# A change to a kernel

A Trainium2 kernel in raw Bass. Each change is traced through the code before it is run; then its result is given, and at the end why.

## The inputs

From the reference program:

~~~python
kernel_name = 'mk_conv_attn_hybrid_d2_conv_nchw512_r4_58bc52'
~~~

The reference program's inputs, by name, type and shape:

~~~text
x: float32 [16, 128, 32, 32]
L0_conv_W1: float32 [8, 8, 16]
L0_conv_W2: float32 [8, 16, 8]
L0_conv_M1: float32 [8, 8]
L0_conv_M2: float32 [8, 8]
L1_attn_W_qkv: float32 [128, 512]
L1_attn_W_out: float32 [256, 128]
L1_attn_b_out: float32 [128]
L1_ffn_w1: float32 [8, 128, 256]
L1_ffn_b1: float32 [8, 256]
L1_ffn_w2: float32 [8, 256, 128]
L1_ffn_b2: float32 [8, 128]
L1_ffn_wg: float32 [128, 8]
L1_ffn_bg: float32 [8]
~~~

## The kernel

This version passes the check below. Parts that the changes do not touch are left out, as marked.

~~~python
from contextlib import ExitStack
import numpy as np
import concourse.bass as bass
from concourse import mybir
F32 = mybir.dt.float32
BF16 = mybir.dt.bfloat16
F32R = mybir.dt.float32r
I32 = mybir.dt.int32
ALU = mybir.AluOpType
ACT = mybir.ActivationFunctionType
AX = mybir.AxisListType
P = 128
IMAGES = 16
SIDE = 32
TOK = SIDE * SIDE
TILES = TOK // P
BANK = 512
HALVES = TOK // BANK
HEADS, DH = 8, 16
GROUP = 4
GROUPS = HEADS // GROUP
SPLITS = 8
CP_SPLIT = P // SPLITS
HID = P // 16
NORM_GROUP = 4
# ... lines 26 to 33 stand in the diff
X_BUFS = 4
STEPS = HEADS * TILES
UNITS = STEPS // 2
GROUP_ROWS = GROUP * TILES
ALL_TOK = IMAGES * TOK
# ... lines 39 to 52 left out
AT_TURN_X = (0, 2)
AT_MAX1 = 1
AT_TURN_O3 = 4
AT_BACK_O = (6, 8)
# ... lines 57 to 64 stand in the diff
AT_TURN_O = (48, 50, 52)
AT_VZ = (54, 56, 58, 60)
AT_DISPATCH = 62
LAG = 2
AT_GAP = 62
AT_PICK = (54, 55, 56, 57, 58, 59, 60)
AT_GATES = 63
AT_AFFINE = 49
AT_HIGH_W = (26, 28)
AT_BIAS = 32
DCT_X = (0, 0, 1, -1, 0, 3, 0, 2)
DCT_Y = (0, 1, 0, -1, 3, 0, 2, 0)
def side_order():
    order = {}
    first = [("turn_x", 0, 0), ("turn_x", 0, 1), ("back_n", 0, 0), ("back_n", 0, 1),
             ("q", 0, 0), ("q", 0, 1), ("k", 0, 0), ("k", 0, 1)]
    for key in first:
        order[key] = len(order)
    for it in range(-1, IMAGES + 1):
        steps = [(AT_MAX1, "max", it, 1), (AT_TURN_O3, "turn_o", it - 1, 3), (AT_MAX0, "max", it + 1, 0),
                 (AT_LOGITS, "logits", it - 1, 0), (AT_DISPATCH, "dispatch", it - 1, 0)]
        if it == IMAGES - 1:
            steps.append((AT_BIAS, "bias", 0, 0))
        steps += [(s, "turn_x", it + 2, c) for c, s in enumerate(AT_TURN_X)]
        steps += [(s, "back_o", it - 1, c) for c, s in enumerate(AT_BACK_O)]
# ... lines 90 to 96 stand in the diff
        for _, kind, j, part in sorted(steps):
            if 0 <= j < IMAGES:
                order[kind, j, part] = len(order)
    return order
def shape_constants():
    def basis(freq):
        r = np.cos(np.pi * freq * (np.arange(SIDE) + 0.5) / SIDE) / np.sqrt(SIDE)
        return r * np.sqrt(2.0) if freq != 0 else r
    c = {}
    dct = np.zeros((P, SIDE, SIDE), np.float32)
    for i, (u, v) in enumerate(zip(DCT_X, DCT_Y)):
        dct[i * CP_SPLIT:(i + 1) * CP_SPLIT] = np.outer(basis(u), basis(v)).astype(np.float32)
    c["dct"] = dct.reshape(P, TOK)
    c["dct_sum"] = dct.astype(np.float64).sum((1, 2)).astype(np.float32).reshape(P, 1)
    ch = np.arange(P)
    c["ident"] = np.eye(P, dtype=np.float32)
    c["group_mean"] = (ch[:, None] // NORM_GROUP == ch[None] // NORM_GROUP).astype(np.float32) / NORM_GROUP
    c["all_mean"] = np.full((P, P), 1.0 / P, np.float32)
    member = (ch[:, None] // CP_SPLIT == np.arange(SPLITS)[None]).astype(np.float32)
    c["split_mean"] = member / CP_SPLIT
# ... lines 117 to 125 stand in the diff
    c["token"] = ((np.arange(TILES)[None] * P + ch[:, None]) * TOP).astype(np.float32)
    c["block"] = np.tile(np.arange(BLOCKS, dtype=np.float32), (P, 1))
    c["starts"] = np.tile((np.arange(MAX_BLOCKS + 1) * SLOTS).astype(np.float32), (P, 1))
    fill = np.zeros((EXPERTS + SPARE, SLOTS, ROW), np.float32)
    spare_row = ALL_TOK * TOP + np.arange((EXPERTS + SPARE) * SLOTS, dtype=np.int32)
    fill[:, :, INDEX_COL] = spare_row.view(np.float32).reshape(EXPERTS + SPARE, SLOTS)
    c["fill"] = fill
    return {k: np.ascontiguousarray(v, dtype=np.float32) for k, v in c.items()}
def build(nc, a, out):
    nc.disable_value_cache = True
    side_at = side_order()
    with ExitStack() as ctx:
        def sb(name, shape, dt=F32):
            return ctx.enter_context(nc.sbuf_tensor(name, shape, dt))
        def sem(name):
            return ctx.enter_context(nc.semaphore(name))
        dct_sum = sb("dct_sum", [P, 1])
# ... lines 143 to 149 stand in the diff
        m1_t = sb("m1_t", [SPLITS, SPLITS])
        m2_t = sb("m2_t", [SPLITS, SPLITS])
        wq = sb("wq", [P, P])
        wk = sb("wk", [P, P])
        wvz = sb("wvz", [P, 2 * P])
        wo1 = sb("wo1", [P, P])
# ... lines 156 to 194 left out
        q_parts = sb("q_parts", [P, 3, TOK], BF16)
        k_parts = sb("k_parts", [P, 3, TOK], BF16)
        big = sb("big", [P, 4 * HEADS * TOK // 2], F32R)
        BIG_Q = HEADS * TOK // 2
        def stack(n):
            return big[0:STACK, n * BIG_Q:(n + 1) * BIG_Q].bitcast(BF16).rearrange("p (h t) -> p h t", h=HEADS)
        q_stack = (stack(0), stack(2))
        k_stack = (stack(1), stack(3))
# ... lines 203 to 207 left out
        W_BUFS = 3
        w_buf = [big_part(W_COLS) for _ in range(W_BUFS)]
        x_high = [big_part(SLOTS) for _ in range(2)]
        x_low = [big_part(SLOTS) for _ in range(2)]
# ... lines 212 to 218 stand in the diff
            taken[0] += cols
            assert taken[0] <= REGION_COLS
            return region[:, taken[0] - cols:taken[0]]
        probs_flat = part(4 * TOK)
        probs = probs_flat.rearrange("p (u i t) -> p u i t", u=2, i=GROUP)
        dct, dot_out = probs_flat[:, 0:TOK], probs_flat[:, TOK:2 * TOK]
        x_flat = part(X_BUFS * TOK)
        x_buf = [x_flat[:, n * TOK:(n + 1) * TOK] for n in range(X_BUFS)]
        w_in_raw = x_flat[:, 0:2 * TOK]
        x_tok = part(TOK).rearrange("p (t c) -> p t c", c=P)
        n2_row = part(TILES * ROW).rearrange("p (t c) -> p t c", c=ROW)
        w_out_raw = part(2 * TOK)
# ... lines 231 to 237 stand in the diff
        on_tok = on_flat.rearrange("p (t c) -> p t c", c=P)
        group_mean, wt_t, wo2 = (on_flat[:, n * P:(n + 1) * P] for n in range(3))
        all_mean, before = (on_flat[:, n * P:(n + 1) * P] for n in (3, 4))
        w1_blocks = on_flat[:, 5 * P:5 * P + SPLITS * HID]
        w2_blocks = on_flat[0:SPLITS * HID, 6 * P:7 * P]
        on_ch = part(TOK)
        t2 = part(TOK)
        taken[0] = 0
        XS_BUFS, YR_BUFS = 8, 3
        xs = [part(SUB * ROW).rearrange("p (j c) -> p j c", c=ROW) for _ in range(XS_BUFS)]
        y_sb = [part(SLOTS) for _ in range(2)]
        y_row = [part(SLOTS).rearrange("p (j c) -> p j c", c=P) for _ in range(YR_BUFS)]
        C_BUFS, T2_FROM = 3, 8
        y_pair = [part(2 * TOK).rearrange("p (t k c) -> p t k c", k=TOP, c=P) for _ in range(C_BUFS)]
        y_sum = [part(TOK) for _ in range(2)]
        result = [part(TOK) for _ in range(C_BUFS)]
        T2_BUFS = 12
        t2_in = [big_part(TOK).bitcast(F32) for _ in range(6)] + [part(TOK) for _ in range(T2_BUFS - 6)]
        ps = ctx.enter_context(nc.psum_tensor("ps", [P, 8, BANK], F32))
        M_BANK, O_BANK, SIDE_BANK = 4, 6, 7
        T_BANK, F_BANK, S_BANK, Y_BANK = 0, 2, 6, 7
        side = ps[:, SIDE_BANK, :]
        side_tiles = side.rearrange("p (t c) -> p t c", c=P)
        def dram(name, shape, dt=F32):
            return nc.dram_tensor(name, shape, dt, kind="Internal").ap()
        q_rows = dram("q_rows", (PAIRS, P, TOK), BF16)
# ... lines 264 to 270 left out
        x_in = [sem(f"x_in{n}") for n in range(X_BUFS)]
# ... lines 272 to 286 left out
        side_ready = sem("side_ready")
        side_free = sem("side_free")
# ... lines 289 to 301 left out
        shift_in = sem("shift_in")
        score_ready = sem("score_ready")
        exp_done = sem("exp_done")
# ... lines 305 to 310 stand in the diff
        picks_done = sem("picks_done")
        gates_done = sem("gates_done")
        gap_exp = sem("gap_exp")
# ... lines 314 to 334 left out
        pair_in = [sem(f"pair_in{n}") for n in range(C_BUFS)]
# ... lines 336 to 338 left out
        t2_in_done = sem("t2_in_done")
        t2_late = sem("t2_late")
        stored = [sem(f"stored{n}") for n in range(C_BUFS)]
# ... lines 342 to 348 stand in the diff
                  (w_gate[:, :], "w_gate"),
                  (region0[:, :], "region0"), (token[:, :], "token"), (block_no[:, :], "block"),
                  (starts[:, :], "starts"),
# ... lines 352 to 357 left out
        X_ORDER = list(range(X_BUFS, IMAGES)) + list(range(X_BUFS))
        def x_loads(k):
            return 16 * (IMAGES // X_BUFS) if k < X_BUFS else 16 * (IMAGES // X_BUFS + k // X_BUFS)
        block = ctx.enter_context(nc.Block())
        @block.sync
        def _(sp):
            sp.dma_start(dct, a["dct"]).then_inc(dct_in, 16)
            for tile, name in consts:
                src = a[name]
                if name == "b_gate":
                    src = src.unsqueeze(0).broadcast_to([P, TILES, EXPERTS])
                sp.dma_start(tile, src).then_inc(const_in, 16)
            def rows_to_dram(k):
# ... lines 371 to 374 left out
                sp.dma_start(q_rows[0:3].rearrange("s p t -> p s t"),
                             q_parts[:, 0:1, :].broadcast_to([P, 3, TOK])).then_inc(rows_out, 16)
                sp.dma_start(q_rows[3:5].rearrange("s p t -> p s t"),
                             q_parts[:, 1:2, :].broadcast_to([P, 2, TOK])).then_inc(rows_out, 16)
# ... lines 379 to 403 left out
            for it in range(-1, IMAGES + 1):
# ... lines 405 to 414 left out
                if it == IMAGES - 1:
                    sp.wait_ge(side_free, side_at["vz", IMAGES - 1, 3] + 1)
# ... lines 417 to 425 left out
                if 1 <= it:
                    sp.wait_ge(side_free, side_at["out", it - 1, 1] + 1)
                    sp.dma_start(t2_dram[it - 1], t2).then_inc(t2_saved, 16)
                    if it + 3 < IMAGES:
                        sp.dma_start(x_buf[(it + 3) % X_BUFS], a["x"][it + 3]).then_inc(x_in[(it + 3) % X_BUFS], 16)
# ... lines 431 to 441 left out
            for b in range(BLOCKS):
# ... lines 443 to 452 left out
                if T2_FROM <= b < T2_FROM + T2_BUFS:
# ... lines 454 to 457 left out
            for k in range(IMAGES):
                if k >= C_BUFS:
                    sp.wait_ge(summed, k - C_BUFS + 1)
# ... lines 461 to 467 stand in the diff
        def _(pool):
            links = [0]
            def link(ins):
                links[0] += 1
                ins.then_inc(pool_chain, 1)
                pool.wait_ge(pool_chain, links[0])
            pool.memset(minus_half[:, :], -0.5).then_inc(setup_pool, 1)
            for n in range(2):
                link(pool.memset(v_aug[n], 0.0))
# ... lines 477 to 482 stand in the diff
            link(pool.memset(n2_row[:, :, P:ROW], 0.0))
            pool.sem_inc(setup_pool, 1)
            pool.wait_ge(setup_dve, 3)
            pool.tensor_tensor(se[:, 4, :], se[:, 3, :], minus_half[:, :], ALU.pow).then_inc(setup_pool, 1)
            def normalise(tok, n):
                v = norm_v[:, n]
                even, odd, s_even, s_odd = (norm6[:, n, :, c] for c in (1, 4, 2, 5))
                pool.tensor_tensor(v[:, 0, :], even, odd, ALU.add)
                pool.tensor_tensor(v[:, 1, :], even, odd, ALU.subtract)
                link(pool.tensor_tensor(v[:, 2, :], s_even, s_odd, ALU.add))
                pool.tensor_scalar(v[:, 3, :], v[:, 0, :], 0.5, None, ALU.mult)
                link(pool.tensor_tensor(v[:, 4, :], v[:, 1, :], v[:, 1, :], ALU.mult))
                link(pool.tensor_scalar(v[:, 5, :], v[:, 4, :], P / 4.0, None, ALU.mult))
                link(pool.tensor_tensor(v[:, 5, :], v[:, 5, :], v[:, 2, :], ALU.add))
                link(pool.tensor_scalar(v[:, 6, :], v[:, 5, :], 1.0 / P, 1e-5, ALU.mult, ALU.add))
                link(pool.tensor_tensor(v[:, 7, :], v[:, 6, :], minus_half[:, 0:TILES], ALU.pow))
                if n:
                    pool.sem_inc(rs2_done, 1)
                link(pool.tensor_tensor(tok, tok, v[:, 3, :].unsqueeze(2).broadcast_to([P, TILES, P]), ALU.subtract))
                return pool.tensor_tensor(tok, tok, v[:, 7, :].unsqueeze(2).broadcast_to([P, TILES, P]), ALU.mult)
# ... lines 503 to 505 left out
            def split(k, n):
                full, parts = ((q_f, q_parts), (k_f, k_parts))[n]
                pool.wait_ge(side_free, side_at[("q", "k")[n], k, 1] + 1)
                if k:
                    pool.wait_ge(rows_out, k * ROWS_INC)
                link(pool.tensor_copy(parts[:, 0, :], full))
                link(pool.tensor_tensor(full, full, parts[:, 0, :], ALU.subtract))
                link(pool.tensor_copy(parts[:, 1, :], full))
                pool.tensor_tensor(parts[:, 2, :], full, parts[:, 1, :], ALU.subtract).then_inc(qk_split, 1)
            def normalise2(k):
                pool.wait_ge(bn2_done, k + 1)
                normalise(n2_row[:, :, 0:P], 1).then_inc(n2_done, 1)
# ... lines 518 to 523 stand in the diff
                    pool.tensor_copy(n2_row[:, :, GATE_COL], gate_v[:, 5, :])
                else:
                    pool.tensor_tensor(n2_row[:, :, GATE_COL], gate_v[:, 3, :], gate_v[:, 5, :], ALU.mult)
                link(pool.tensor_scalar(n2_row[:, :, INDEX_COL].bitcast(I32), token[:, :], float(k * TOK * TOP + n), None,
                                        ALU.add))
# ... lines 529 to 533 left out
            def slots(k):
                pool.wait_ge(place_done, k + 1)
                link(pool.tensor_tensor(picked[:, :, :], pick[:, :, :],
                                        place[:, :].unsqueeze(1).broadcast_to([P, TOP, TILES * EXPERTS]), ALU.mult))
                each = picked[:, :, :].rearrange("p n (t e) -> p (n t) e", e=EXPERTS)
                four = tree[:, :].rearrange("p (r e) -> p r e", e=4)
                link(pool.tensor_tensor(four, each[:, :, 0:4], each[:, :, 4:8], ALU.add))
                link(pool.tensor_tensor(four[:, :, 0:2], four[:, :, 0:2], four[:, :, 2:4], ALU.add))
                link(pool.tensor_tensor(four[:, :, 0], four[:, :, 0], four[:, :, 1], ALU.add))
                link(pool.tensor_copy(slot[:, :], four[:, :, 0]))
# ... lines 544 to 547 left out
                pool.wait_ge(sent[0], (k + 1) * SENT_INC)
                tag(k, 1)
                send(1)
            norm1(0)
# ... lines 552 to 557 stand in the diff
                    slots(it - 2)
                if it + 2 < IMAGES:
                    split(it + 2, 0)
                if 0 <= it - 2:
# ... lines 562 to 567 stand in the diff
                        pool.tensor_tensor(w_parts[:, :, at + FF:at + 2 * FF], raw.rearrange("p (e c) -> p e c", c=FF),
                                           w_parts[:, :, at:at + FF].bitcast(F32), ALU.subtract).then_inc(w_low, 1)
                        pool.wait_ge(w_low, n + 1)
                if 0 <= it - 1 < IMAGES:
# ... lines 572 to 579 left out
            for k in range(IMAGES):
                pool.wait_ge(pair_in[k % C_BUFS], (k // C_BUFS + 1) * 16)
                if k >= 2:
                    pool.wait_ge(sum_turned, k - 1)
                pool.tensor_tensor(y_sum[k % 2].rearrange("p (t c) -> p t c", c=P), y_pair[k % C_BUFS][:, :, 0, :],
                                   y_pair[k % C_BUFS][:, :, 1, :], ALU.add).then_inc(summed, 1)
        @block.tensor
        def _(pe):
# ... lines 588 to 607 left out
            def turn_x(k, c):
                if c == 0:
                    pe.wait_ge(x1_done, k + 1)
                pe.wait_ge(side_free, side_at["turn_x", k, c])
                for t in range(4):
                    at = c * BANK + t * P
                    mm = pe.transpose(side_tiles[:, t, :], x_buf[k % X_BUFS][:, at:at + P], ident[:, :])
                mm.then_inc(side_ready, 1)
            def back_n(k, c):
                pe.wait_ge(n1_done, k + 1)
                pe.wait_ge(side_free, side_at["back_n", k, c])
                for t in range(4):
                    mm = pe.transpose(side_tiles[:, t, :], x_tok[:, 4 * c + t, :], ident[:, :])
                mm.then_inc(side_ready, 1)
            def project(kind, k, c, w):
                pe.wait_ge(side_free, side_at[kind, k, c])
                pe.matmul(side, w[:, :], norm_ch[k % 2][:, c * BANK:(c + 1) * BANK], start=True,
# ... lines 625 to 635 stand in the diff
                    pe.wait_ge(stack_in[k % 2][h // GROUP], (k // 2 + 1) * STACK_INC)
                for c in range(HALVES):
                    unit = k * 2 * STEPS + 2 * n + c
                    if unit >= 2:
                        pe.wait_ge(max_done, unit - 1)
                    pe.matmul(ps[:, M_BANK + c, :], q_stack[k % 2][0:SHIFT_ROW, h, t * P:(t + 1) * P],
                              k_stack[k % 2][0:SHIFT_ROW, h, c * BANK:(c + 1) * BANK], start=True,
                              stop=True).then_inc(full_ready, 1)
            def turn_maxima(k, g):
                pe.wait_ge(max_joined, 2 * k + g + 1)
                pe.wait_ge(side_free, side_at["max", k, g])
                pe.matmul(ps[0:GROUP_ROWS, SIDE_BANK, 0:P], row_max[:, g * GROUP_ROWS:(g + 1) * GROUP_ROWS], ident[:, :],
                          start=True, stop=True).then_inc(side_ready, 1)
            def scores(k, s):
# ... lines 650 to 652 left out
                for i in range(2):
                    h = g * GROUP + 2 * p + i
                    mm = pe.matmul(ps[:, 2 * (s % 2) + i, :], k_stack[k % 2][:, h, t * P:(t + 1) * P],
                                   q_stack[k % 2][:, h, c * BANK:(c + 1) * BANK], start=True, stop=True)
                mm.then_inc(score_ready, 1)
            def values(k, u):
                g, c, t = u // 16, u // 8 % 2, u % TILES
                if u == 0:
                    pe.wait_ge(side_free, side_at["vz", k, 3] + 1)
                if t == 0 and 4 * k + u // TILES:
                    pe.wait_ge(o_copied, 4 * k + u // TILES)
                for r in range(GROUP):
                    mm = pe.matmul(ps[32 * r:32 * r + 32, O_BANK, :], v_aug[k % 2][:, t, g * GROUP + r, :],
                                   probs[:, u % 2, r, :], start=(t == 0), stop=(t == TILES - 1))
                mm.then_inc(value_done, 1)
            def turn_o(k, n):
                pe.wait_ge(o_copied, 4 * k + n + 1)
                pe.wait_ge(side_free, side_at["turn_o", k, n])
                for t in range(4):
                    mm = pe.transpose(side_tiles[:, t, :], o_sb[n][:, t * P:(t + 1) * P], ident[:, :])
                mm.then_inc(side_ready, 1)
            def back_o(k, c):
                pe.wait_ge(side_free, side_at["back_o", k, c])
# ... lines 676 to 693 stand in the diff
                for t in range(4):
                    at = c * BANK + t * P
                    mm = pe.transpose(side_tiles[:, t, :], t2[:, at:at + P], ident[:, :])
                mm.then_inc(side_ready, 1)
            def gate_logits(k):
                pe.wait_ge(side_free, side_at["logits", k, 0])
                for t in range(TILES):
                    mm = pe.matmul(ps[:, SIDE_BANK, t * EXPERTS:(t + 1) * EXPERTS], t2[:, t * P:(t + 1) * P], gate_c[:, :],
                                   start=True, stop=True)
                mm.then_inc(side_ready, 1)
            def hidden_bias():
                pe.wait_ge(w_raw_in, 32)
                pe.wait_ge(side_free, side_at["bias", 0, 0])
                for e in range(EXPERTS):
                    for f in range(FT):
                        n = e * FT + f
                        mm = pe.matmul(ps[:, SIDE_BANK, e:e + 1], w_out_raw[:, n * P:(n + 1) * P], b1[:, n:n + 1],
                                       start=(f == 0), stop=(f == FT - 1))
                mm.then_inc(side_ready, 1)
            def dispatch(k):
                cols = (TILES + 1) * EXPERTS
                pe.wait_ge(chosen_done, k + 1)
                pe.wait_ge(side_free, side_at["dispatch", k, 0])
                pe.matmul(ps[:, SIDE_BANK, 0:cols], before_bf[:, :], chosen[:, 0:cols], start=True, stop=False)
                for d in range(1, TILES + 1):
                    mm = pe.matmul(ps[:, SIDE_BANK, d * EXPERTS:cols], ones_bf[:, :], chosen[:, 0:cols - d * EXPERTS],
                                   start=False, stop=(d == TILES))
                mm.then_inc(side_ready, 1)
# ... lines 722 to 731 left out
            for it in range(-1, IMAGES + 1):
                here, nxt, prep, post = 0 <= it < IMAGES, it + 1 < IMAGES, it + 2 < IMAGES, it >= 1
                for s in range(STEPS):
                    if here:
                        pe.wait_ge(exp_done, it * STEPS + s + 1)
                    if here and s + 2 < STEPS:
# ... lines 738 to 742 left out
                    if here and s % 2:
                        values(it, s // 2)
                    if prep and s in AT_TURN_X:
                        turn_x(it + 2, AT_TURN_X.index(s))
                    if here and s == AT_MAX1:
                        turn_maxima(it, 1)
                    if post and s == AT_TURN_O3:
                        turn_o(it - 1, 3)
                    if post and s in AT_BACK_O:
                        back_o(it - 1, AT_BACK_O.index(s))
                    if prep and s in AT_BACK_N:
                        back_n(it + 2, AT_BACK_N.index(s))
                    if prep and s in AT_Q:
                        project("q", it + 2, AT_Q.index(s), wq)
# ... lines 757 to 764 stand in the diff
                        turn_maxima(it + 1, 0)
                    if it == IMAGES - 1 and s == AT_BIAS:
                        hidden_bias()
                    if post and s in AT_TURN_T2:
                        turn_t2(it - 1, AT_TURN_T2.index(s))
                    if post and s == AT_LOGITS:
                        gate_logits(it - 1)
                    if here and s in AT_TURN_O:
                        turn_o(it, AT_TURN_O.index(s))
                    if nxt and s in AT_VZ:
                        values_and_z(it + 1, AT_VZ.index(s))
                    if post and s == AT_DISPATCH:
                        dispatch(it - 1)
            def turn_block(b):
# ... lines 779 to 781 left out
                for j in range(SUB):
                    mm = pe.transpose(ps[:, T_BANK + b % 2, j * P:(j + 1) * P], xs[b % XS_BUFS][:, j, 0:P], ident[:, :])
                mm.then_inc(turned, 1)
# ... lines 785 to 796 left out
            def second(b):
                if b >= 1:
                    pe.wait_ge(y_done, b)
                for f in range(FT):
                    pe.wait_ge(h_done, b * FT + f + 1)
                    mm = three_passes(ps[:, S_BANK, :], w_buf[b % W_BUFS], W2H + f * P, W2L + f * P,
                                      h_high[b % 2][f], h_low[b % 2][f], f == 0, f == FT - 1)
                mm.then_inc(second_done, 1)
            def turn_y(b):
# ... lines 806 to 808 left out
                for j in range(SUB):
                    mm = pe.transpose(ps[:, Y_BANK, j * P:(j + 1) * P], y_sb[b % 2][:, j * P:(j + 1) * P], ident[:, :])
                mm.then_inc(y_turned, 1)
# ... lines 812 to 823 left out
            for k in range(IMAGES):
# ... lines 825 to 829 left out
                for t in range(TILES):
                    mm = pe.transpose(ps[:, 2 * (k % 2) + t // 4, (t % 4) * P:(t % 4 + 1) * P],
                                      y_sum[k % 2][:, t * P:(t + 1) * P], ident[:, :])
                mm.then_inc(sum_turned, 1)
        @block.scalar
        def _(act):
            for n, k in enumerate(X_ORDER):
                if n >= X_BUFS:
                    act.wait_ge(stats_done, n - X_BUFS + 1)
                act.dma_start(x_buf[k % X_BUFS], a["x"][k]).then_inc(x_in[k % X_BUFS], 16)
# ... lines 840 to 843 left out
            def affine(k):
                act.wait_ge(x_in[k % X_BUFS], x_loads(k))
                act.activation(x_buf[k % X_BUFS], x_buf[k % X_BUFS], ACT.Identity, scale=slope[:, k:k + 1],
                               bias=offset[:, k:k + 1]).then_inc(x1_done, 1)
            def x_out(k, c):
                if c == 0 and k:
                    act.wait_ge(side_ready, side_at["back_n", k - 1, 1] + 1)
                act.wait_ge(side_ready, side_at["turn_x", k, c] + 1)
                act.activation(x_tok[:, 4 * c:4 * c + 4, :], side_tiles, ACT.Copy).then_inc(side_free, 1)
            def norm_out(k, c):
                act.wait_ge(side_ready, side_at["back_n", k, c] + 1)
                act.activation(norm_ch[k % 2][:, c * BANK:(c + 1) * BANK], side, ACT.Copy).then_inc(side_free, 1)
            def projected(kind, k, c, dst):
                act.wait_ge(side_ready, side_at[kind, k, c] + 1)
                if c == 0 and k:
                    act.wait_ge(qk_split, 2 * k)
# ... lines 860 to 869 stand in the diff
            def t2_out(k, c):
                if c == 0 and k:
                    act.wait_ge(sent[1], k * SENT_INC)
                act.wait_ge(side_ready, side_at["turn_t2", k, c] + 1)
                act.activation(n2_row[:, 4 * c:4 * c + 4, 0:P], side_tiles, ACT.Copy).then_inc(side_free, 1)
# ... lines 875 to 877 left out
            def weights(k, s):
# ... lines 879 to 882 left out
                act.activation(probs[:, u % 2, 2 * p:2 * p + 2, :], ps[:, 2 * (s % 2):2 * (s % 2) + 2, :], ACT.Exp,
                               scale=DH ** -0.5).then_inc(exp_done, 1)
            def copy_o(k, n):
                act.wait_ge(value_done, k * UNITS + (n + 1) * TILES)
                if k:
                    act.wait_ge(side_ready, side_at["turn_o", k - 1, n] + 1)
                act.activation(o_sb[n], ps[:, O_BANK, :], ACT.Copy).then_inc(o_copied, 1)
            act.wait_ge(setup_done, 1)
            affine(0)
            for c in range(HALVES):
                x_out(0, c)
            affine(1)
            for c in range(HALVES):
# ... lines 896 to 900 left out
            for it in range(-1, IMAGES + 1):
                here, nxt, prep, post = 0 <= it < IMAGES, it + 1 < IMAGES, it + 2 < IMAGES, it >= 1
                for s in range(STEPS):
# ... lines 904 to 909 left out
                    if it == IMAGES - 1 and s in AT_HIGH_W:
                        n = AT_HIGH_W.index(s)
                        act.wait_ge(w_raw_in, 32)
                        at, raw = ((W1H, w_in_raw), (W2H, w_out_raw))[n]
                        act.activation(w_parts[:, :, at:at + FF], raw.rearrange("p (e c) -> p e c", c=FF),
                                       ACT.Copy).then_inc(w_high, 1)
# ... lines 916 to 933 left out
            def high(b):
# ... lines 935 to 937 left out
                act.activation(x_high[b % 2], ps[:, T_BANK + b % 2, :], ACT.Copy).then_inc(x_high_done, 1)
# ... lines 939 to 961 left out
            for k in range(IMAGES):
                act.wait_ge(result_done, k + 1)
                act.dma_start(out[k], result[k % C_BUFS]).then_inc(stored[k % C_BUFS], 16)
            for n in range(C_BUFS):
                act.wait_ge(stored[n], ((IMAGES - 1 - n) // C_BUFS + 1) * 16)
        @block.vector
        def _(dve):
            dve.wait_ge(dct_in, 16)
            for done, k in enumerate(X_ORDER):
                raw = x_buf[k % X_BUFS]
                dve.wait_ge(x_in[k % X_BUFS], (done // X_BUFS + 1) * 16)
# ... lines 973 to 989 left out
            def link(ins):
                links[0] += 1
                ins.then_inc(setup_chain, 1)
                dve.wait_ge(setup_chain, links[0])
            dve.tensor_copy(se[:, 0, :], moments[:, :, 0]).then_inc(setup_dve, 1)
            dve.wait_ge(setup_pe, 1)
            link(dve.tensor_copy(offset[:, :], ps[:, 0, 0:IMAGES]))
            link(dve.tensor_tensor(se[:, 1, :], se[:, 0, :], offset[:, :], ALU.subtract))
            link(dve.tensor_tensor(se[:, 1, :], se[:, 1, :], se[:, 1, :], ALU.mult))
            dve.tensor_tensor(se[:, 2, :], se[:, 1, :], moments[:, :, 1], ALU.add).then_inc(setup_dve, 1)
            dve.wait_ge(setup_pe, 2)
            dve.tensor_scalar(se[:, 3, :], ps[:, 1, 0:IMAGES], 1e-5, None, ALU.add).then_inc(setup_dve, 1)
            dve.wait_ge(setup_dve, 3)
            link(dve.tensor_scalar(se[:, 1, :], offset[:, :], dct_sum[:, 0:1], None, ALU.mult))
            link(dve.tensor_tensor(se[:, 1, :], stats[:, :, 12], se[:, 1, :], ALU.subtract))
            dve.wait_ge(setup_pool, 3)
            dve.tensor_tensor(se[:, 5, :], se[:, 1, :], se[:, 4, :], ALU.mult).then_inc(setup_dve, 1)
# ... lines 1007 to 1013 left out
            link(dve.tensor_scalar(se[0:SPLITS, 10, :], se[0:SPLITS, 10, :], 1.0, None, ALU.add))
            dve.reciprocal(se[0:SPLITS, 9, :], se[0:SPLITS, 10, :]).then_inc(setup_dve, 1)
            dve.wait_ge(setup_act, 2)
            link(dve.tensor_scalar(se[:, 11, :], se[:, 11, :], 1.0, None, ALU.add))
            link(dve.reciprocal(se[:, 11, :], se[:, 11, :]))
            dve.wait_ge(setup_pe, 8)
            link(dve.tensor_tensor(se[:, 1, :], se[:, 11, :], ps[:, 7, 0:IMAGES], ALU.mult))
            link(dve.tensor_tensor(se[:, 2, :], se[:, 1, :], se[:, 4, :], ALU.mult))
# ... lines 1022 to 1028 stand in the diff
            link(dve.tensor_copy(base[:, :], region0[:, :]))
            dve.sem_inc(setup_done, 1)
            chain = [0]
            def then(ins):
# ... lines 1033 to 1035 left out
            def moments_of(tok, n, half, filling, done):
                dve.wait_ge(side_free, filling + 1)
# ... lines 1038 to 1041 left out
            def maximum(k, n):
                for c in range(HALVES):
                    dve.wait_ge(full_ready, k * 2 * STEPS + 2 * n + c + 1)
                    dve.tensor_reduce(half_max[:, c, n:n + 1], ps[:, M_BANK + c, :], AX.X, ALU.max).then_inc(max_done, 1)
            def join(k, g):
                at = slice(g * GROUP_ROWS, (g + 1) * GROUP_ROWS)
                dve.wait_ge(max_done, k * 2 * STEPS + (g + 1) * STEPS)
                dve.tensor_tensor(row_max[:, at], half_max[:, 0, at], half_max[:, 1, at], ALU.max).then_inc(max_joined, 1)
            def shift(k, g):
                turned_max = ps[0:GROUP_ROWS, SIDE_BANK, 0:P]
                dve.wait_ge(side_ready, side_at["max", k, g] + 1)
                if 2 * k + g:
                    dve.wait_ge(shift_in, (2 * k + g) * SHIFT_INC)
                then(dve.tensor_scalar(max_parts[:, 0, :], turned_max, -1.0, None, ALU.mult))
                then(dve.scalar_tensor_tensor(max_rest[:, :], turned_max, -1.0, max_parts[:, 0, :], ALU.mult, ALU.subtract))
                dve.sem_inc(side_free, 1)
# ... lines 1058 to 1060 left out
            def scale_o(k, n):
                g, c = divmod(n, 2)
                by_head = side_tiles.rearrange("p t (r w) -> p t r w", w=32)
                dve.wait_ge(side_ready, side_at["turn_o", k, n] + 1)
                if k and n == 0:
                    dve.wait_ge(side_ready, side_at["back_o", k - 1, 1] + 1)
                then(dve.reciprocal(o_recip[:, :, :], by_head[:, :, :, DH]))
                dve.tensor_tensor(on_tok.rearrange("p t (h d) -> p t h d", d=DH)[:, 4 * c:4 * c + 4, g * GROUP:(g + 1) * GROUP, :],
# ... lines 1069 to 1079 stand in the diff
            def by_expert(ap):
                return ap.rearrange("p (t e) -> p t e", e=EXPERTS)
            def wide(ap):
                return ap.unsqueeze(2).broadcast_to([P, TILES, EXPERTS])
            logits, is_best, score, rest_l = (gate[:, n, :] for n in range(4))
            best, top, gap = (gate_v[:, n, :] for n in range(3))
            def logits_out(k):
                dve.wait_ge(side_ready, side_at["logits", k, 0] + 1)
                dve.wait_ge(rs2_done, k + 1)
                then(dve.tensor_tensor(by_expert(logits), by_expert(ps[:, SIDE_BANK, 0:TILES * EXPERTS]),
                                       wide(norm_v[:, 1, 7, :]), ALU.mult))
                dve.sem_inc(side_free, 1)
            def choose(k, step):
                if step == 0:
                    then(dve.tensor_tensor(logits, logits, b_gate[:, :], ALU.add))
                    then(dve.tensor_reduce(best, by_expert(logits), AX.X, ALU.max))
                elif step in (1, 4):
                    src, value = (logits, best) if step == 1 else (rest_l, gap)
                    then(dve.tensor_tensor(by_expert(is_best), by_expert(src), wide(value), ALU.is_equal))
                    then(dve.tensor_tensor(score, is_best, rank[:, :], ALU.mult))
                elif step in (2, 5):
                    n = (2, 5).index(step)
# ... lines 1102 to 1104 left out
                    then(dve.tensor_tensor(by_expert(pick[:, n, :]), by_expert(rank[:, :]), wide(top), ALU.is_equal))
# ... lines 1106 to 1118 left out
            def bias_out():
                dve.wait_ge(side_ready, side_at["bias", 0, 0] + 1)
                then(dve.tensor_tensor(bias_tab[:, :, 2], b2_t[:, :], ps[:, SIDE_BANK, 0:EXPERTS], ALU.add))
                dve.sem_inc(bias_done, 1)
                dve.sem_inc(side_free, 1)
            def places(k):
                dve.wait_ge(side_ready, side_at["dispatch", k, 0] + 1)
                if k:
                    dve.wait_ge(slots_done, k)
                then(dve.tensor_tensor(place[:, :].rearrange("p (t e) -> p t e", e=EXPERTS),
                                       ps[:, SIDE_BANK, 0:TILES * EXPERTS].rearrange("p (t e) -> p t e", e=EXPERTS),
                                       base[:, :].unsqueeze(1).broadcast_to([P, TILES, EXPERTS]), ALU.add))
                then(dve.tensor_tensor(base[:, :], base[:, :],
                                       ps[:, SIDE_BANK, TILES * EXPERTS:(TILES + 1) * EXPERTS], ALU.add))
                dve.sem_inc(place_done, 1)
                dve.sem_inc(side_free, 1)
            for c in range(HALVES):
                moments_of(x_tok, 0, c, side_at["turn_x", 0, c], bn1_done)
            for it in range(-1, IMAGES + 1):
                here, nxt, prep, post = 0 <= it < IMAGES, it + 1 < IMAGES, it + 2 < IMAGES, it >= 1
                if here:
                    join(it, 1)
                for s in range(STEPS):
                    if nxt:
                        maximum(it + 1, s)
                    if here and s == AT_MAX1:
                        shift(it, 1)
                    if prep and s - 2 * LAG in AT_TURN_X:
                        c = AT_TURN_X.index(s - 2 * LAG)
                        if c == 0:
                            dve.wait_ge(n1_done, it + 2)
# ... lines 1150 to 1155 stand in the diff
                    if nxt and s == STEPS // 2 - 1:
                        join(it + 1, 0)
                    if nxt and s == AT_MAX0:
                        shift(it + 1, 0)
                    if it == IMAGES - 1 and s == AT_BIAS:
                        bias_out()
                    if post and s - 2 * LAG in AT_TURN_T2:
                        c = AT_TURN_T2.index(s - 2 * LAG)
                        if c == 0 and it >= 2:
                            dve.wait_ge(n2_done, it - 1)
                        moments_of(n2_row, 1, c, side_at["turn_t2", it - 1, c], bn2_done)
                    if post and s == AT_LOGITS:
                        logits_out(it - 1)
                    if post and s in AT_PICK:
                        choose(it - 1, AT_PICK.index(s))
                    if here and s in AT_TURN_O:
                        scale_o(it, AT_TURN_O.index(s))
                    if post and s == AT_DISPATCH:
                        places(it - 1)
                    if post and s == AT_GATES:
# ... lines 1176 to 1180 left out
            then(dve.tensor_tensor(count_cmp[:, :, :], column(0).unsqueeze(2).broadcast_to([P, EXPERTS, MAX_BLOCKS + 1]),
# ... lines 1182 to 1197 left out
            dve.tensor_scalar(table_i[:, 0, :], expert_no, float(EXPERTS - 1), None, ALU.min).then_inc(table_done, 1)
# ... lines 1199 to 1224 left out
            dve.wait_ge(t2_in_done, T2_BUFS * 16)
            for k in range(IMAGES):
                dve.wait_ge(sum_turned, k + 1)
                if k >= C_BUFS:
                    dve.wait_ge(stored[k % C_BUFS], (k // C_BUFS) * 16)
                if k == T2_BUFS:
                    dve.wait_ge(t2_late, (IMAGES - T2_BUFS) * 16)
                dve.tensor_tensor(result[k % C_BUFS], t2_in[k % T2_BUFS],
                                  ps[:, 2 * (k % 2):2 * (k % 2) + 2, :].rearrange("p a b -> p (a b)"),
                                  ALU.add).then_inc(result_done, 1)
# ... lines 1235 to 1270 left out
~~~

## The check

Each version is built for the chip and then run in the instruction-level simulator with its race detector on. The run must end, and the outputs must be finite and agree with the reference within bounds. A version can fail by a data race, a semaphore race, a deadlock, NaN or inf, wrong values, a read of memory that it has not written, or a refusal by the build. The simulator fills memory that was never written with NaN and refuses most reads of bytes that still belong to an earlier tile.

## Change 1, to the kernel above

~~~diff
--- before.py
+++ after.py
@@ -26,8 +26,10 @@
 EXPERTS, FF = 8, 256
 FT = FF // P
 SLICES = EXPERTS * FT
-REACH = 2
-STRIP = (2 * REACH + 1) * P
+FADE = float(np.exp(-1.0 / np.e))
+PIECES = 4
+PIECE = TOK // PIECES
+EDGE = 64
 PAIRS = 6
 SHIFT_ROW = PAIRS * DH
 STACK = SHIFT_ROW + 3
@@ -57,8 +59,9 @@
 AT_BACK_N = (12, 14)
 AT_Q = (16, 18)
 AT_K = (20, 22)
-AT_DECAY = ((24, 26, 28, 30), (34, 36, 38, 40))
-AT_OUT = (31, 41)
+AT_OUT = (32, 36)
+AT_FORWARD = (8, 11, 14, 17)
+AT_BACKWARD = (20, 23, 26, 29)
 AT_MAX0 = 33
 AT_TURN_T2 = (42, 44)
 AT_LOGITS = 53
@@ -90,7 +93,7 @@
         steps += [(s, "back_n", it + 2, c) for c, s in enumerate(AT_BACK_N)]
         steps += [(s, "q", it + 2, c) for c, s in enumerate(AT_Q)]
         steps += [(s, "k", it + 2, c) for c, s in enumerate(AT_K)]
-        steps += [(AT_DECAY[c][0], "out", it - 1, c) for c in range(HALVES)]
+        steps += [(s, "out", it - 1, c) for c, s in enumerate(AT_OUT)]
         steps += [(s, "turn_t2", it - 1, c) for c, s in enumerate(AT_TURN_T2)]
         steps += [(s, "turn_o", it, a) for a, s in enumerate(AT_TURN_O)]
         steps += [(s, "vz", it + 1, b) for b, s in enumerate(AT_VZ)]
@@ -117,9 +120,9 @@
     c["split_spread"] = np.ascontiguousarray(member.T)
     pos = np.arange(TOK, dtype=np.float64)
     norm = 1.0 / np.exp(-np.abs(pos[None] - pos[:, None]) / np.e).sum(-1)
-    dist = np.abs(np.arange(STRIP)[None] - REACH * P - ch[:, None]).astype(np.float64)
-    strip = np.exp(-dist / np.e)
-    c["decay"] = np.stack([strip * norm[t * P:(t + 1) * P, None] for t in (0, TILES // 2, TILES - 1)], 1)
+    middle = norm[TOK // 2]
+    c["middle"] = np.full((P, 1), middle * (1.0 - np.exp(-2.0 / np.e)), np.float32)
+    c["edges"] = np.tile(np.stack([norm[:EDGE], norm[-EDGE:]]) / middle, (P, 1, 1))
     c["rank"] = np.tile((EXPERTS - np.arange(EXPERTS)).astype(np.float32), (P, TILES))
     c["before"] = (ch[:, None] < ch[None]).astype(np.float32)
     c["region0"] = np.tile((np.arange(EXPERTS) * REGION).astype(np.float32), (P, 1))
@@ -143,7 +146,10 @@
         ident = sb("ident", [P, P])
         split_mean = sb("split_mean", [P, SPLITS])
         split_spread = sb("split_spread", [SPLITS, P])
-        decay = sb("decay", [P, 3, STRIP])
+        fade = sb("fade", [P, 1])
+        edges = sb("edges", [P, 2, EDGE])
+        middle = sb("middle", [P, 1])
+        tail = sb("tail", [P, 1])
         rank = sb("rank", [P, TILES * EXPERTS])
         before_bf = sb("before_bf", [P, P], BF16)
         ones_bf = sb("ones_bf", [P, P], BF16)
@@ -212,7 +218,7 @@
         h_high = [[big_part(SLOTS) for _ in range(FT)] for _ in range(2)]
         h_low = [[big_part(SLOTS) for _ in range(FT)] for _ in range(2)]
         REGION_COLS = 4 * TOK + X_BUFS * TOK + TOK + TILES * ROW + 2 * TOK + 2 * TOK + 4 * TOK + 2 * TOK + 2 * TOK \
-            + 3 * TOK
+            + 4 * TOK
         region = sb("region", [P, REGION_COLS])
         taken = [0]
         def part(cols):
@@ -231,7 +237,8 @@
         norm_ch = [w_out_raw[:, n * TOK:(n + 1) * TOK] for n in range(2)]
         q_f, k_f = part(TOK), part(TOK)
         v_aug = [part(2 * TOK).rearrange("p (t h w) -> p t h w", t=TILES, h=HEADS) for _ in range(2)]
-        z = [part(TOK).rearrange("p (t c) -> p t c", c=P) for _ in range(2)]
+        z = [part(TOK) for _ in range(2)]
+        forward = part(TOK)
         o_flat = part(2 * TOK)
         o_sb = [o_flat[:, n * BANK:(n + 1) * BANK] for n in range(4)]
         on_flat = part(TOK)
@@ -305,6 +312,11 @@
         value_done = sem("value_done")
         o_copied = sem("o_copied")
         recip_done = sem("recip_done")
+        edges_done = sem("edges_done")
+        forward_done = sem("forward_done")
+        tail_done = sem("tail_done")
+        backward_done = sem("backward_done")
+        x2_done = sem("x2_done")
         t2_saved = sem("t2_saved")
         rs2_done = sem("rs2_done")
         gap_done = sem("gap_done")
@@ -342,7 +354,7 @@
         consts = [(dct_sum[:, :], "dct_sum"), (ident[:, :], "ident"), (group_mean, "group_mean"),
                   (all_mean, "all_mean"), (before, "before"),
                   (split_mean[:, :], "split_mean"), (split_spread[:, :], "split_spread"),
-                  (decay[:, :, :], "decay"), (rank[:, :], "rank"),
+                  (edges[:, :, :], "edges"), (middle[:, :], "middle"), (rank[:, :], "rank"),
                   (m1_t[:, :], "m1_t"), (m2_t[:, :], "m2_t"), (w1_blocks, "w1_blocks"), (w2_blocks, "w2_blocks"),
                   (wq[:, :], "wq"), (wk[:, :], "wk"), (wvz[:, 0:P], "wv"), (wo1[:, :], "wo1"), (wt_t, "wt_t"),
                   (wo2, "wo2"), (b_out[:, :], "b_out"), (b1[:, :], "b1"), (b2_t[:, :], "b2_t"),
@@ -461,7 +473,7 @@
                 sp.dma_start(y_pair[k % C_BUFS].rearrange("p t k c -> p t (k c)"),
                              y_dram[k * TOK * TOP:(k + 1) * TOK * TOP, :]
                              .rearrange("(t p k) c -> p t (k c)", p=P, k=TOP)).then_inc(pair_in[k % C_BUFS], 16)
-                if k + T2_BUFS - C_BUFS >= T2_BUFS and k + T2_BUFS - C_BUFS < IMAGES:
+                if C_BUFS <= k < C_BUFS + IMAGES - T2_BUFS:
                     sp.wait_ge(result_done, k - C_BUFS + 1)
                     sp.dma_start(t2_in[k - C_BUFS], t2_dram[k - C_BUFS + T2_BUFS]).then_inc(t2_late, 16)
         @block.gpsimd
@@ -477,6 +489,7 @@
                 link(pool.memset(v_aug[n][:, :, :, DH:DH + 1], 1.0))
             for n in range(2):
                 link(pool.memset(k_stack[n][SHIFT_ROW:STACK, :, :], 1.0))
+            pool.memset(fade[:, :], FADE)
             pool.memset(chosen[:, :], 0.0)
             pool.memset(ones_bf[:, :], 1.0)
             pool.memset(bias_tab[:, :, 3:4], 0.0)
@@ -518,6 +531,16 @@
             def mark(k):
                 pool.wait_ge(picks_done, k + 1)
                 pool.tensor_tensor(chosen[:, 0:TILES * EXPERTS], pick[:, 0, :], pick[:, 1, :], ALU.add).then_inc(chosen_done, 1)
+            def scale_edges(k):
+                ends = z[k % 2].rearrange("p (n t) -> p n t", t=EDGE)[:, 0:TOK // EDGE:TOK // EDGE - 1, :]
+                pool.wait_ge(side_free, side_at["vz", k, 3] + 1)
+                pool.tensor_tensor(ends, ends, edges[:, :, :], ALU.mult).then_inc(edges_done, 1)
+                pool.wait_ge(edges_done, k + 1)
+            def add_decayed(k):
+                x1 = x_buf[k % X_BUFS]
+                pool.wait_ge(backward_done, PIECES * (k + 1))
+                pool.tensor_tensor(x1, x1, z[k % 2], ALU.add).then_inc(x2_done, 1)
+                pool.wait_ge(x2_done, k + 1)
             def tag(k, n):
                 if n == 0:
                     pool.wait_ge(gates_done, k + 1)
@@ -552,6 +575,8 @@
             split(0, 0)
             split(0, 1)
             for it in range(-1, IMAGES + 2):
+                if 0 <= it < IMAGES:
+                    scale_edges(it)
                 if it + 2 < IMAGES:
                     norm1(it + 2)
                 if 0 <= it - 2:
@@ -562,6 +587,8 @@
                     send_second(it - 2)
                 if it + 2 < IMAGES:
                     split(it + 2, 1)
+                if 0 <= it < IMAGES:
+                    add_decayed(it)
                 if it == IMAGES - 1:
                     for n, (at, raw) in enumerate(((W1H, w_in_raw), (W2H, w_out_raw))):
                         pool.wait_ge(w_high, n + 1)
@@ -625,11 +652,15 @@
                           stop=True).then_inc(side_ready, 1)
             def values_and_z(k, b):
                 pe.wait_ge(side_free, side_at["vz", k, b])
-                for t in range(2):
-                    at = (2 * b + t) * P
-                    mm = pe.matmul(ps[:, SIDE_BANK, t * 2 * P:(t + 1) * 2 * P], norm_ch[k % 2][:, at:at + P], wvz[:, :],
-                                   start=True, stop=True)
-                mm.then_inc(side_ready, 1)
+                if b < HALVES:
+                    for t in range(4):
+                        at = b * BANK + t * P
+                        mm = pe.matmul(side_tiles[:, t, :], norm_ch[k % 2][:, at:at + P], wvz[:, 0:P], start=True, stop=True)
+                    mm.then_inc(side_ready, 1)
+                else:
+                    c = b - HALVES
+                    pe.matmul(side, wvz[:, P:2 * P], norm_ch[k % 2][:, c * BANK:(c + 1) * BANK], start=True,
+                              stop=True).then_inc(side_ready, 1)
             def full_scores(k, n):
                 h, t = divmod(n, TILES)
                 if n % GROUP_ROWS == 0:
@@ -676,18 +707,9 @@
                 for t in range(4):
                     mm = pe.transpose(side_tiles[:, t, :], on_tok[:, 4 * c + t, :], ident[:, :])
                 mm.then_inc(side_ready, 1)
-            def decay_tile(k, c, n):
-                t = 4 * c + n
-                if n == 0:
-                    pe.wait_ge(side_free, side_at["out", k, c])
-                near = range(max(0, t - REACH), min(TILES, t + REACH + 1))
-                for kt in near:
-                    at = (t - kt + REACH) * P
-                    edge = 0 if kt == 0 else 2 if kt == TILES - 1 else 1
-                    pe.matmul(side_tiles[:, n, :], z[k % 2][:, kt, :], decay[:, edge, at:at + P],
-                              start=(n == 0 and kt == near[0]), stop=False)
             def project_out(k, c):
-                pe.matmul(side, wo1[:, :], on_ch[:, c * BANK:(c + 1) * BANK], start=False,
+                pe.wait_ge(side_free, side_at["out", k, c])
+                pe.matmul(side, wo1[:, :], on_ch[:, c * BANK:(c + 1) * BANK], start=True,
                           stop=True).then_inc(side_ready, 1)
             def turn_t2(k, c):
                 pe.wait_ge(side_free, side_at["turn_t2", k, c])
@@ -757,8 +779,6 @@
                     if prep and s in AT_K:
                         project("k", it + 2, AT_K.index(s), wk)
                     for c in range(HALVES):
-                        if post and s in AT_DECAY[c]:
-                            decay_tile(it - 1, c, AT_DECAY[c].index(s))
                         if post and s == AT_OUT[c]:
                             project_out(it - 1, c)
                     if nxt and s == AT_MAX0:
@@ -860,10 +880,14 @@
                 act.activation(dst[:, c * BANK:(c + 1) * BANK], side, ACT.Copy).then_inc(side_free, 1)
             def vz_out(k, b):
                 act.wait_ge(side_ready, side_at["vz", k, b] + 1)
-                pair = side.rearrange("p (t w) -> p t w", t=2)
-                act.activation(v_aug[k % 2][:, 2 * b:2 * b + 2, :, 0:DH],
-                               pair[:, :, 0:P].rearrange("p t (h d) -> p t h d", d=DH), ACT.Copy)
-                act.activation(z[k % 2][:, 2 * b:2 * b + 2, :], pair[:, :, P:2 * P], ACT.Copy).then_inc(side_free, 1)
+                if b < HALVES:
+                    act.activation(v_aug[k % 2][:, 4 * b:4 * b + 4, :, 0:DH],
+                                   side_tiles.rearrange("p t (h d) -> p t h d", d=DH), ACT.Copy).then_inc(side_free, 1)
+                else:
+                    c = b - HALVES
+                    if c == 0 and k >= 2:
+                        act.wait_ge(x2_done, k - 1)
+                    act.activation(z[k % 2][:, c * BANK:(c + 1) * BANK], side, ACT.Copy).then_inc(side_free, 1)
             def back_o_out(k, c):
                 act.wait_ge(side_ready, side_at["back_o", k, c] + 1)
                 act.activation(on_ch[:, c * BANK:(c + 1) * BANK], side, ACT.Copy).then_inc(side_free, 1)
@@ -1022,7 +1046,7 @@
             link(dve.tensor_scalar(slope[:, :], se[:, 2, :], 1.0, None, ALU.add))
             link(dve.scalar_tensor_tensor(offset[:, :], se[:, 2, :], -1.0, offset[:, :], ALU.mult, ALU.mult))
             dve.wait_ge(setup_pe, 10)
-            link(dve.tensor_copy(wvz[:, P:2 * P], ps[:, 0, 0:P]))
+            link(dve.tensor_scalar(wvz[:, P:2 * P], ps[:, 0, 0:P], middle[:, 0:1], None, ALU.mult))
             link(dve.tensor_copy(before_bf[:, :], before))
             link(dve.tensor_tensor(gate_c[:, :], w_gate[:, :], ps[:, 2, 0:EXPERTS], ALU.subtract))
             link(dve.tensor_scalar(bias_tab[:, :, 0:FT], b1[:, :].rearrange("p (e f) -> p e f", f=FT), -1.0, None, ALU.mult))
@@ -1069,11 +1093,35 @@
                                   by_head[:, :, :, 0:DH],
                                   o_recip[:, :, :].unsqueeze(3).broadcast_to([P, TILES // 2, GROUP, DH]),
                                   ALU.mult).then_inc(side_free, 1)
+            def fade_forward(k, n):
+                if n == 0:
+                    dve.wait_ge(edges_done, k + 1)
+                else:
+                    dve.wait_ge(forward_done, PIECES * k + n)
+                at = n * PIECE
+                start = forward[:, at - 1:at] if n else 0.0
+                dve.tensor_tensor_scan(forward[:, at:at + PIECE], fade[:, :].broadcast_to([P, PIECE]),
+                                       z[k % 2][:, at:at + PIECE], start, ALU.mult, ALU.add).then_inc(forward_done, 1)
+            def fade_backward(k, n):
+                if n == 0:
+                    dve.wait_ge(forward_done, PIECES * (k + 1))
+                    dve.tensor_scalar(tail[:, :], forward[:, TOK - 1:TOK], FADE / (1.0 - FADE * FADE), None,
+                                      ALU.mult).then_inc(tail_done, 1)
+                    dve.wait_ge(tail_done, k + 1)
+                else:
+                    dve.wait_ge(backward_done, PIECES * k + n)
+                at = TOK - (n + 1) * PIECE
+                start = z[k % 2][:, at + PIECE:at + PIECE + 1] if n else tail[:, :]
+                dve.tensor_tensor_scan(z[k % 2][:, at:at + PIECE][:, ::-1], fade[:, :].broadcast_to([P, PIECE]),
+                                       forward[:, at:at + PIECE][:, ::-1], start, ALU.mult,
+                                       ALU.add).then_inc(backward_done, 1)
             def add_attention(k, c):
                 at = slice(c * BANK, (c + 1) * BANK)
                 if k and c == 0:
                     dve.wait_ge(t2_saved, 16 * k)
                     dve.wait_ge(side_ready, side_at["logits", k - 1, 0] + 1)
+                if c == 0:
+                    dve.wait_ge(x2_done, k + 1)
                 dve.wait_ge(side_ready, side_at["out", k, c] + 1)
                 dve.scalar_tensor_tensor(t2[:, at], side, b_out[:, 0:1], x_buf[k % X_BUFS][:, at], ALU.add,
                                          ALU.add).then_inc(side_free, 1)
@@ -1150,6 +1198,10 @@
                         moments_of(x_tok, 0, c, side_at["turn_x", it + 2, c], bn1_done)
                     if post and s == AT_TURN_O3:
                         scale_o(it - 1, 3)
+                    if here and s in AT_FORWARD:
+                        fade_forward(it, AT_FORWARD.index(s))
+                    if here and s in AT_BACKWARD:
+                        fade_backward(it, AT_BACKWARD.index(s))
                     for c in range(HALVES):
                         if post and s == AT_OUT[c]:
                             add_attention(it - 1, c)
~~~

### Trace

1. The diff, in order.
- Constants: REACH and STRIP go; FADE, PIECES=4, PIECE=256 and EDGE=64 come.
- AT_DECAY goes. AT_OUT moves from (31, 41) to (32, 36). AT_FORWARD and AT_BACKWARD are new.
- side_order: "out" is entered at AT_OUT[c] instead of AT_DECAY[c][0].
- Constants "middle" [P,1] and "edges" [P,2,64] replace "decay"; SBUF tiles fade, edges, middle and tail are added.
- Region grows by TOK columns: z becomes flat [P,TOK], with a single `forward`.
- Five semaphores are added. The t2_in condition is rewritten.
- Pool: memset of fade, scale_edges and add_decayed.
- PE: values_and_z writes v for b=0,1 and z for b=2,3. decay_tile goes, and project_out now waits and starts its own group.
- ACT: vz_out. DVE: wvz scaled by middle, fade_forward, fade_backward and an x2_done wait.

2. Does the algebra hold? With a=FADE, f[t]=a·f[t-1]+z[t]. A reversed scan g[t]=a·g[t+1]+f[t] gives sum of a^|i-t|·z[i]/(1-a²), provided g[TOK]=a/(1-a²)·f[TOK-1]. `FADE / (1.0 - FADE * FADE)` is that value. `middle * (1.0 - np.exp(-2.0 / np.e))` cancels the denominator, because a²=exp(-2/e). The old strip multiplied by norm of the source token (the partition), and `edges` scales source tokens 0..63 and 960..1023 of z. At distance 64 the deviation is about exp(-23.5). The values agree.

3. Layouts. `pe.matmul(side, wvz[:, P:2 * P], norm_ch[...])` gives [channel, token], 512 fp32 columns, one bank. x_buf is [channel, token] too, so `x1 + z` fits. The `ends` view has 16 blocks of 64 and takes step 15 from 0, which is blocks 0 and 15: [P,2,64], the shape of `edges`. For v, b=0,1 fill four tiles each, which covers t=0..7. These four matmuls each have start=True in one bank. The Trainium skill's PSUM page says first_mm clears bits and not data, and each is a complete group in its own columns, so nothing is lost.

4. Space. decay freed 3·640·4 = 7680 B per partition. Added are 4096 B for the region, 512 B for edges and some small tiles. The total shrinks.

5. Is z[k%2] overwritten too soon? ACT's `act.wait_ge(x2_done, k - 1)` for k=2 needs one increment, from add_decayed(0). That add followed `backward_done >= 4`, so both DVE scans of image 0 and the pool's read are over. For k=15 it needs 14, from image 13. Closed for both parities.

6. Is `forward` reused safely? fade_forward(k,0) waits edges_done ≥ k+1. The pool issues scale_edges(k) after add_decayed(k-1), which waited backward_done ≥ 4k, so all reads of the previous `forward` and `tail` have ended. Inside an image, fade_forward(k,n) waits forward_done ≥ 4k+n before reading column at-1. fade_backward(k,n) waits backward_done ≥ 4k+n before reading column at+256. tail is guarded by tail_done ≥ k+1.

7. fade is set by an unlinked pool memset. It precedes the linked memset of n2_row on the same queue. The GPSIMD page says each core takes instruction N+1 only after its share of N, and completion needs all eight cores. So a completed later pool instruction covers fade, and edges_done carries it to DVE.

8. Scan operands: two SBUF tensors and a [P,1] start or an immediate, all from partition 0 and fp32, so no quadrants differ. The reversed slices have step -1. Whether the builder's slicing accepts this is not stated by the Trainium skill; no printed line forbids it.

9. x_buf[k] is changed by the pool after PE's turn_x(k), two iterations earlier. add_attention(k,0) waits x2_done ≥ k+1 before reading it. The pool does add_decayed(it) within its iteration it, and its demand backward_done ≥ 4(it+1) is met by DVE at step 29 of iteration it. No loop with add_attention(it) at the next iteration's step 32 shows up.

10. The side bank's ordinals come next. Each fill waits for side_free equal to its ordinal, so PE's issue order must equal the order of `sorted(steps)`. What now shares a step with "out"? The steps 32 and 36 are to be compared with the other kinds: turn_x 0,2; max 1 and 33; turn_o 4 and 48..52; back_o 6,8; back_n 12,14; q 16,18; k 20,22; turn_t2 42,44; logits 53; vz 54..60; dispatch 62. None is 32 or 36. The remaining kind is bias, with `AT_BIAS = 32`, appended `if it == IMAGES - 1`. That is a tie at step 32 for it=15.

11. How is the tie ordered? The tuples are (32, "bias", 0, 0) and (32, "out", 14, 0). "bias" sorts before "out". Let n be the number of earlier fills. Then side_at["bias",0,0]=n and side_at["out",14,0]=n+1. In earlier iterations bias is absent and no tie exists, so iterations 1..14 run normally.

12. How does PE issue them at it=15, s=32? post is true, and the text of the loop body has `if post and s == AT_OUT[c]: project_out(it - 1, c)` first. Next come `if nxt and s == AT_MAX0` and then `if it == IMAGES - 1 and s == AT_BIAS: hidden_bias()`. project_out(14,0) comes first with `pe.wait_ge(side_free, side_at["out", k, c])`, which is side_free ≥ n+1.

13. Can side_free reach n+1 there? Each earlier fill is released once, which gives n. The next release belongs to bias: bias_out increments side_free only after `side_ready >= side_at["bias", 0, 0] + 1` = n+1. side_ready is raised by PE's hidden_bias, which stands behind the blocked project_out on the same in-order PE stream. Releases of later fills need PE fills that are later still. So PE waits for ever.

14. Did the earlier version have this tie? "out" was entered at 24 and 34, with bias at 32 between them, and project_out ran at 31 and 41. c=0 was released near step 31 and c=1 began at 34, so bias had its own place. The move of AT_OUT[0] to 32 creates the clash.

15. Remaining place: `C_BUFS <= k < C_BUFS + IMAGES - T2_BUFS` is 3 ≤ k < 7, the same as k-3 ≥ 0 and k+9 < 16. It is unchanged in effect.

16. Weighing: the scans, buffers and arithmetic hold on the printed lines. The one certain fault is the ordinal inversion at iteration 15, step 32, met on every schedule before any output is stored. The reversed slice is a small build risk. The forecast is a deadlock on side_free between project_out(14, 0) and hidden_bias.

Verdict before the run: it deadlocks (chance of passing: 4 in 100).

### Result

The version deadlocked.

~~~text
DeadlockException: Deadlock detected!
simulate(): machine quiescent with 21 timeline(s) still parked — deadlock:
  core 0 I-16999: parked on SemWait { wait: SyncWait { sync_type: semaphore, id: 122, ant_name: Some("side_free"), wait_mode: sem_ge_imm, wait_value: Some(399), wait_reg: None }, receive_overhead_ns: 29 }
  core 0 I-22965: parked on SemWait { wait: SyncWait { sync_type: semaphore, id: 140, ant_name: Some("score_ready"), wait_mode: sem_ge_imm, wait_value: Some(996), wait_reg: None }, receive_overhead_ns: 8 }
  core 0 I-30218: parked on SemWait { wait: SyncWait { sync_type: semaphore, id: 121, ant_name: Some("side_ready"), wait_mode: sem_ge_imm, wait_value: Some(400), wait_reg: None }, receive_overhead_ns: 7 }
  core 0 I-4824: parked on SemWait { wait: SyncWait { sync_type: semaphore, id: 125, ant_name: Some("bn2_done"), wait_mode: sem_ge_imm, wait_value: Some(15), wait_reg: None }, receive_overhead_ns: 35 }
[cut]
~~~

## Trying a fix

Steps 10 to 13 found this. Counting fills gives bias ordinal 398 and `out` 14 ordinal 399: `side_free` 399 is `project_out(14, 0)`. `side_ready` 400 is `add_attention(14, 0)`, which DVE likewise runs before `bias_out`. Bias needs its own earlier step; 31 is free.

~~~diff
--- before.py
+++ after.py
@@ -75,5 +75,5 @@
 AT_AFFINE = 49
 AT_HIGH_W = (26, 28)
-AT_BIAS = 32
+AT_BIAS = 31
 DCT_X = (0, 0, 1, -1, 0, 3, 0, 2)
 DCT_Y = (0, 1, 0, -1, 3, 0, 2, 0)
~~~

At step 31 no other kind fills the side bank, so `side_order`, PE and DVE all put bias before `out` of image 14, with ordinals 398 and 399 unchanged. `hidden_bias` still comes after the weight copies of steps 26 and 28, which also wait for `w_raw_in`. No space or count changes. What remains is the risk of a wrong value or a race that the stop hid in the last iterations; earlier iterations already ran the new scans. Chance of passing: 88 in 100.

The patched version passed the check.

The run confirms that step 31 ends the wait and that nothing hidden behind it fails; the patched version was not run on a chip. It cures the fault, and gives up no overlap or part of the change that the printed lines show. "Bias needs its own earlier step" is too strong: by the printed lines 34 would serve too. That `hidden_bias` "still comes after the weight copies" rests on left-out Scalar lines; its own `w_raw_in` wait suffices.

## Why change 1 failed

The rule comes from the code: each fill waits for its ordinal on `side_free`, so the sort's order must match every engine's issue order. Before the change, "out" entered the sort at 24 and 34, so bias at 32 shared its step with no other fill. A chip would be harmed too (not run): the skill's hang page lists an unsatisfiable set of semaphore waits as a cause of hangs.

The trace in hindsight. The forecast of a deadlock was right. Steps 10 to 13 decided it, and they hold. Step 13 followed only the PE side; by the printed loop the Vector queue is also held, in `add_attention(14, 0)` ahead of `bias_out`, and moving the one constant mends both. Step 8 left open whether the reversed slices build; the failing version reached the simulator, so they do. The patched version keeps the scans, `middle` and `edges`, so its pass shows no fault in them within the check's bounds.

To carry over. When a change moves a step constant in a schedule whose semaphore ordinals come from a sort, look for ties in every iteration, the special last one included, and compare the sort's tie-break with the order of the `if` statements in each engine's loop.
